# A change to a kernel

A Trainium2 kernel in raw Bass. Each change is traced through the code before it is run; then its result is given, and at the end why.

## The inputs

From the reference program:

~~~python
kernel_name = 'mk_decoder_preln_d4_seqx_r8_9bbc5f'
~~~

The reference program's inputs, by name, type and shape:

~~~text
x: float32 [8, 128, 128]
ctx_2048: float32 [8, 120, 256]
mask_BxS2_if0: int32 [8, 120]
mask_BxS2_ik0: int32 [8, 120]
L0_attn_W_Q: float32 [128, 128]
L0_attn_W_K: float32 [128, 128]
L0_attn_W_V: float32 [128, 128]
L0_attn_W_O: float32 [128, 128]
L0_xattn_W_in: float32 [128, 128]
L0_xattn_b_in: float32 [128]
L0_xattn_g_res: float32 [128]
L0_xattn_g_init: float32 [256]
L0_ffn_gate_w: float32 [128, 8]
L0_ffn_gate_b: float32 [8]
L0_ffn_w1: float32 [8, 128, 512]
L0_ffn_b1: float32 [8, 512]
L0_ffn_w2: float32 [8, 512, 128]
L0_ffn_b2: float32 [8, 128]
L1_attn_ln1_g: float32 [128]
L1_attn_ln1_b: float32 [128]
L1_attn_ln2_g: float32 [128]
L1_attn_ln2_b: float32 [128]
L1_attn_W1: float32 [128, 512]
L1_attn_b1: float32 [512]
L1_attn_W2: float32 [512, 128]
L1_attn_b2: float32 [128]
L1_xattn_b: float32 [1]
L1_ffn_router_w: float32 [8, 128]
L1_ffn_router_b: float32 [8]
L1_ffn_lang_w: float32 [4, 128]
L1_ffn_lang_b: float32 [4]
L1_ffn_w1: float32 [8, 128, 512]
L1_ffn_b1: float32 [8, 512]
L1_ffn_w2: float32 [8, 512, 128]
L1_ffn_b2: float32 [8, 128]
L2_attn_W_in: float32 [128, 512]
L2_attn_conv_w: float32 [4, 256, 256]
L2_attn_conv_b: float32 [256]
L2_attn_W_x: float32 [256, 96]
L2_attn_W_dt: float32 [64, 256]
L2_attn_b_dt: float32 [256]
L2_attn_A_log: float32 [256, 16]
L2_attn_D: float32 [256]
L2_attn_W_out: float32 [256, 128]
L2_xattn_Wq: float32 [128, 1024]
L2_xattn_Wkv: float32 [256, 2048]
L2_xattn_null_kv: float32 [2, 64]
L2_xattn_Wout: float32 [1024, 128]
L2_xattn_ln_scale: float32 [128]
L2_xattn_ln_bias: float32 [128]
L2_ffn_shared_w1: float32 [256, 128]
L2_ffn_shared_w2: float32 [128, 256]
L2_ffn_expert_w1: float32 [8, 256, 128]
L2_ffn_expert_w2: float32 [8, 128, 256]
L2_ffn_router_w: float32 [8, 128]
L2_ffn_ln_gamma: float32 [128]
L2_ffn_ln_beta: float32 [128]
L3_attn_w_qkv: float32 [128, 384]
L3_attn_w_out: float32 [128, 128]
L3_xattn_W_in: float32 [128, 128]
L3_xattn_b_in: float32 [128]
L3_xattn_g_res: float32 [128]
L3_xattn_g_init: float32 [256]
L3_ffn_Wg: float32 [128, 8]
L3_ffn_bg: float32 [8]
L3_ffn_W1: float32 [8, 128, 512]
L3_ffn_b1: float32 [8, 512]
L3_ffn_W2: float32 [8, 512, 128]
L3_ffn_b2: float32 [8, 128]
~~~

## The kernel

This version passes the check below. Parts that the changes do not touch are left out, as marked.

~~~python
from contextlib import ExitStack
import numpy as np
import concourse.bass as bass
from concourse import mybir
F32 = mybir.dt.float32
F32R = mybir.dt.float32r
BF16 = mybir.dt.bfloat16
I32 = mybir.dt.int32
U16 = mybir.dt.uint16
ACT = mybir.ActivationFunctionType
ALU = mybir.AluOpType
AX = mybir.AxisListType
P = 128
B, S, D = 8, 128, 128
TOK = B * S
M, CTX = 120, 256
LN_EPS = 1e-5
HALF = 512
DEPOOL_EPS = 0.001
NEG = -1e30
PT0, OB, MB = 4, 6, 7
# ... lines 22 to 24 left out
        self.sem, self.total = sem, 0
    def take(self, count):
        base = self.total
        self.total += count
        return Share(self.sem, base)
class Share:
    def __init__(self, sem, base):
        self.sem, self.base = sem, base
    def upto(self, n):
        return self.sem, n + self.base
class Chain:
    def __init__(self, eng, sem):
        self.eng, self.sem, self.base, self.n = eng, sem, 0, 0
# ... lines 38 to 47 left out
    def link(self, ins):
        self.step(ins)
        self.settle()
    def enter(self, i, per):
        self.base, self.n, self.i, self.per = self.base + self.n, 0, i, per
    def leave(self, trips):
        assert self.n == self.per, (self.n, self.per)
        self.base, self.n, self.i = self.base + trips * self.per, 0, None
def strided(flat, n, step, width):
    return bass.AP(tensor=flat.tensor, offset=flat.offset, ap=[flat.ap[0], [step, n], [1, width]])
def bcast(ap, axis, n):
    new = ap.unsqueeze(axis)
    shape = list(new.shape)
    shape[axis] = n
    return new.to_broadcast(shape)
class Norm:
    def __init__(self, k, src=None, again=False, eps=LN_EPS):
        self.k, self.src, self.again, self.eps = k, k.x if src is None else src, again, eps
        self.var_ready = k.sig["var_ready"].take(1)
        self.rstd_ready = k.sig["rstd_ready"].take(1)
        self.xn_ready = k.sig["xn_ready"].take(B)
# ... lines 69 to 87 left out
def token_stats(k, dve, src, bs):
    for b in bs:
        k.dchain.step(dve.bn_stats(k.bn[:, b, :], src[:, b, :]))
    k.dchain.settle()
    for b in bs:
        k.dchain.step(dve.bn_aggr(k.mv[:, b, :], k.bn[:, b, :]))
# ... lines 94 to 96 left out
        self.turned = k.sig["x_turned"].take(2)
        self.xT_ready = k.sig["xnT_ready"].take(2)
# ... lines 99 to 105 left out
    def scalar(self, act, scale=1.0, bias=0.0):
# ... lines 107 to 111 left out
class Attention:
    STEPS = 2 * B
    def __init__(self, k, norm, turn, kind, setup=None):
        self.k, self.norm, self.turn, self.kind = k, norm, turn, kind
# ... lines 116 to 120 left out
        self.T = M if kind == "context" else S
# ... lines 122 to 125 left out
        sig = k.sig
# ... lines 127 to 130 left out
        self.s_done = sig["sa_s_done"].take(n)
        self.max_ready = sig["sa_max_ready"].take(n)
        self.p_ready = sig["sa_p_ready"].take(n)
        self.pt_done = sig["sa_pt_done"].take(n)
        self.pT_ready = sig["sa_pT_ready"].take(n)
        self.av_done = sig["sa_av_done"].take(n)
        self.o_ready = sig["sa_o_ready"].take(B)
# ... lines 138 to 188 left out
    def project_values(self, pe, wv):
        k = self.k
        for b in range(B):
            m = pe.matmul(k.ps[:, 6 + b // 4, b % 4 * P:(b % 4 + 1) * P], k.xnT[:, b * P:(b + 1) * P], wv,
                          start=True, stop=True)
            if b % 4 == 3:
                m.then_inc(self.vp_done.sem, 1)
# ... lines 196 to 204 left out
    def scores(self, pe, s):
        k = self.k
        b, i, p = s // 2, s % 2, s // 2 % 2
        if i == 0:
            pe.wait_ge(*self.kv_ready.upto(b + 1))
            if s == 0 and self.proj:
                pe.wait_ge(*self.v_ready.upto(2))
        if s >= 2:
            pe.wait_ge(*self.p_ready.upto(s - 1))
        units = (2 * i, 2 * i + 1)
        out = [k.ps[:, u, :].rearrange("q (h t) -> q h t", t=P)[:, 0:self.per, 0:self.T] for u in units]
        mask = self.kind != "packed"
        for o in out if mask else ():
            if self.kind == "context":
                pe.matmul(o, k.ones, bcast(k.key_row[:, b * M:(b + 1) * M], 1, self.per), start=True, stop=False)
            else:
                pe.matmul(o, k.ident16, bcast(k.causal if self.kind == "rope" else k.band, 1, self.per),
                          start=True, stop=False)
        passes = ((k.q_high, k.kb_high), (k.q_low, k.kb_high), (k.q_high, k.kb_low))
        for j, (q, kb) in enumerate(passes):
            for u, o in zip(units, out):
                g = slice(32 * u, 32 * u + 32)
                m = pe.matmul(o, q[p][g, :], kb[p][g, 0:self.per, 0:self.T], start=not mask and j == 0, stop=j == 2)
        m.then_inc(self.s_done.sem, 1)
    def turn_weights(self, pe, s):
        k = self.k
        pe.wait_ge(*self.p_ready.upto(s + 1))
        if s == 0:
            pe.wait_ge(*self.turn.xT_ready.upto(2))
        else:
            pe.wait_ge(*self.pT_ready.upto(s))
        for j in range(self.hp):
            t = pe.transpose(k.ps[0:self.T, PT0 + j // 4, j % 4 * P:(j % 4 + 1) * P], k.pair[s % 2][:, j, 0:self.T], k.ident)
        t.then_inc(self.pt_done.sem, 1)
    def times_v(self, pe, s):
        k = self.k
        b, i = s // 2, s % 2
        pe.wait_ge(*self.pT_ready.upto(s + 1))
        if i == 0:
            pe.wait_ge(*self.vb_ready.upto(b + 1))
            pe.wait_ge(*self.o_ready.upto(b))
        if self.dh == 8:
            order = [(j, j // 2, j % 2) for j in (0, 2, 4, 6, 1, 3, 5, 7)]
        else:
            order = [(j, j, 0) for j in range(4)]
        last = 1 if self.dh == 8 else 0
        for j, g, slot in order:
            m = pe.matmul(k.ps[32 * g:32 * g + 32, OB, i * P:(i + 1) * P], k.v_block[b % 2][0:self.T, i * self.hp + j, :],
                          k.pT[s % 2][0:self.T, j, :], start=slot == 0, stop=slot == last)
        m.then_inc(self.av_done.sem, 1)
# ... lines 255 to 281 left out
        src = k.r if self.kind == "self" else k.x
# ... lines 283 to 304 left out
    def keys(self, dve):
        k = self.k
        if self.kind == "packed":
            for h in range(2):
                dve.wait_ge(*self.qk_done.upto(2 * h + 2))
                dve.tensor_copy(k.k_all[:, h * HALF:(h + 1) * HALF], k.ps[:, 2 * h + 1, :])\
                    .then_inc(self.turned_qk.sem, 2)
                if h == 0:
                    dve.wait_ge(*self.q_ready.upto(1))
                    dve.wait_ge(*self.turned_qk.upto(2))
                    self.query_key_parts(dve, k.dchain, 0)
                    self.key_blocks(dve, 0)
            return
        four = lambda v: v.rearrange("p (b t) -> p b t", t=S)
        for h in range(2):
            for j in range(2):
                q = slice((2 * j) * HALF, (2 * j + 1) * HALF)
                r = slice((2 * j + 1) * HALF, (2 * j + 2) * HALF)
                dve.wait_ge(*self.qk_done.upto(4 * h + 2 * j + 2))
                k.dchain.step(dve.tensor_tensor(four(k.terms[h][:, q]), four(k.ps[:, 4 * h + 2 * j, :]),
                                                bcast(k.cosT, 1, 4), ALU.mult))
                dve.tensor_tensor(four(k.terms[h][:, r]), four(k.ps[:, 4 * h + 2 * j + 1, :]),
                                  bcast(k.sinT, 1, 4), ALU.mult).then_inc(self.turned_qk.sem, 1)
    def maxima(self, dve, s):
        k = self.k
        i = s % 2
        dve.wait_ge(*self.s_done.upto(s + 1))
        if s >= 2:
            dve.wait_ge(*self.p_ready.upto(s - 1))
        if self.per == 4:
            src = k.ps[:, 2 * i:2 * i + 2, :].rearrange("q u (h t) -> q (u h) t", t=P)
            dst = k.nmx[i][:, 0:8]
        else:
            src = k.ps[:, 2 * i:2 * i + 2, :].rearrange("q u (h t) -> q u h t", t=P)[:, :, 0:self.per, 0:self.T]
            dst = k.nmx[i][:, 0:4].rearrange("q (u h) -> q u h", u=2)
        dve.tensor_reduce(dst, src, AX.X, ALU.max, negate=True).then_inc(self.max_ready.sem, 1)
# ... lines 341 to 354 left out
        rec = k.rec[0][:, 0:self.H]
# ... lines 356 to 431 left out
    def values_of(self, pool, b):
# ... lines 433 to 436 left out
        src = self.v[0:self.T, b, :]
# ... lines 438 to 465 left out
    def values(self, act):
        k = self.k
        for h in range(2):
            act.wait_ge(*self.vp_done.upto(h + 1))
            act.activation(k.v_tok[:, 4 * h:4 * h + 4, :], k.ps[:, 6 + h, :].rearrange("t (b n) -> t b n", b=4), ACT.Copy)\
                .then_inc(self.v_ready.sem, 1)
    def queries(self, act):
        k = self.k
        for h in range(2):
            act.wait_ge(*self.qk_done.upto(2 * h + 1))
            act.activation(k.q_all[:, h * HALF:(h + 1) * HALF], k.ps[:, 2 * h, :], ACT.Copy, scale=Q_SCALE)\
                .then_inc(self.q_ready.sem, 1)
    def weights(self, act, s):
        k = self.k
        i = s % 2
        act.wait_ge(*self.max_ready.upto(s + 1))
        if s >= 2:
            act.wait_ge(*self.pt_done.upto(s - 1))
        for j in range(self.hp):
            at = j % self.per * P
            e = act.activation(k.pair[i][:, j, 0:self.T], k.ps[:, 2 * i + j // self.per, at:at + self.T], ACT.Exp,
                               bias=k.nmx[i][:, j:j + 1])
        e.then_inc(self.p_ready.sem, 1)
    def outputs(self, act, b):
        k = self.k
        act.wait_ge(*self.av_done.upto(2 * b + 2))
        if b:
            act.wait_ge(*self.back_done.upto(b))
        act.activation(k.o_aug, k.ps[:, OB, 0:2 * P], ACT.Copy).then_inc(self.o_ready.sem, 1)
# ... lines 495 to 500 left out
class Experts:
    def __init__(self, k, norm, turn, kind):
        self.k, self.norm, self.turn, self.kind = k, norm, turn, kind
# ... lines 504 to 509 left out
        sig = k.sig
# ... lines 511 to 650 left out
    def hidden(self, act, i, ps, late=None):
        k = self.k
        for p in ps:
            for h in range(2):
                n = self.item(i, p, h)
                act.wait_ge(*self.o_done.upto(n - 1))
                for c in range(self.nf):
                    act.wait_ge(*self.h_done.upto(self.nf * n + c + 1))
                    bias, scale = 0.0, 1.0
                    if p == "shared":
                        scale = k.bit_scale[:, c:c + 1]
                    elif self.kind == "bit":
                        scale = k.bit_scale[:, bass.ds((2 * i + p) * 2 + (2 + c) if h == 0 else i * 4 + (2 * p + 2 + c), 1)]
                    elif self.kind == "dense":
                        bias = k.cols[:, k.col["dense_b1"] + c:k.col["dense_b1"] + c + 1]
                    else:
                        j = k.col[self.kind + "_b1"] + c
                        bias = k.cols[:, bass.ds((2 * i + p) * 4 + j if h == 0 else i * 8 + (4 * p + j), 1)]
# ... lines 669 to 740 left out
    def route(self, dve):
# ... lines 742 to 778 left out
        last = dve.tensor_reduce(k.rank[:, :, :], k.more[:, :, :, :], AX.X, ALU.add)
# ... lines 780 to 798 left out
    def __init__(self, k, norm, turn, w_inT, setup=None):
        self.k, self.norm, self.turn, self.w_inT, self.setup = k, norm, turn, w_inT, setup
        self.bank = 2 if setup else 0
        self.y_done = k.sig["dp_y_done"].take(2)
# ... lines 803 to 829 left out
    def __init__(self, k, gain, bias, eps=LN_EPS):
        self.k, self.gain, self.bias, self.eps = k, gain, bias, eps
        self.var_ready = k.sig["var_ready"].take(1)
        self.rstd_ready = k.sig["rstd_ready"].take(1)
# ... lines 834 to 856 left out
        self.ready = k.sig["dense_start"].take(1)
# ... lines 858 to 865 left out
class Mamba:
    N, K, C = 16, 4, 2
    def __init__(self, k, norm, turn):
        self.k, self.norm, self.turn = k, norm, turn
        sig = k.sig
# ... lines 871 to 895 left out
        self.y_done = [t(f"y_done{c}", self.N) for c in range(2)]
# ... lines 897 to 926 left out
        for bank in range(4, 8):
# ... lines 928 to 975 left out
    def scalar(self, act):
# ... lines 977 to 988 left out
        for o in range(2):
            for h in range(2):
                act.wait_ge(*self.conv_done.upto(2 * o + h + 1))
                j = k.col["conv_b"] + o
                act.activation(k.u[:, o, h * HALF:(h + 1) * HALF], k.ps[:, 2 * o + h, :], ACT.Silu,
                               bias=k.cols[:, j:j + 1]).then_inc(self.u_ready.sem, 1)
# ... lines 995 to 1009 left out
        with act.Fori(0, self.N // 2) as i:
            for q in range(2):
                n = 2 * i + q
                for c in range(2):
# ... lines 1014 to 1016 left out
                    act.activation(k.dA[c][:, :, 1:S], k.delta[:, c, :].rearrange("p (b t) -> p b t", t=S)[:, :, 1:S],
                                   ACT.Exp, scale=k.a_neg[:, bass.ds(n + 16 * c, 1)]).then_inc(self.dA_ready[c].sem, 1)
# ... lines 1019 to 1023 left out
        for c in range(2):
            act.wait_ge(*self.scanned[c].upto(self.N))
            act.activation(k.s_lasts[:, c, self.N, :], self.last_of(c), ACT.Copy).then_inc(self.lasts_ready.sem, 1)
    def last_of(self, c):
        return self.k.s[c][:, :].rearrange("p (b t) -> p b t", t=S)[:, :, S - 1]
    def vector(self, dve):
# ... lines 1030 to 1040 left out
        src = k.ps[:, 6:8, :].rearrange("p a n -> p (a n)")
# ... lines 1042 to 1046 left out
        for c in range(2):
# ... lines 1048 to 1050 left out
            dve.tensor_tensor(k.du[:, c, :], k.delta[:, c, :], k.u[:, c, :], ALU.mult).then_inc(self.du_ready.sem, 1)
# ... lines 1052 to 1058 left out
        with dve.Fori(0, self.N) as n:
            for c in range(2):
                dve.wait_ge(*self.b_done.upto(n + 1))
                dve.wait_ge(*self.scanned[c].upto(n))
                dve.tensor_tensor(k.dbu[c][:, :], k.ps[:, 0:2, :].rearrange("p a n -> p (a n)"), k.du[:, c, :],
                                  ALU.mult).then_inc(self.dbu_done.sem, 1)
# ... lines 1065 to 1067 left out
                dve.tensor_tensor_scan(k.s[c][:, :], k.dA[c][:, :, :].rearrange("p b t -> p (b t)"), k.dbu[c][:, :],
                                       0.0, ALU.mult, ALU.add).then_inc(self.scanned[c].sem, 1)
        for c in range(2):
            j = k.col["ssm_d"] + c
            dve.wait_ge(*self.y_done[c].upto(self.N))
# ... lines 1073 to 1079 left out
            dve.tensor_tensor(k.yg[:, c, :], k.yg[:, c, :], k.gate[:, c, :], ALU.mult).then_inc(self.yg_ready.sem, 1)
# ... lines 1081 to 1085 left out
    def pool(self, pool):
        k = self.k
        pool.wait_ge(*self.turn.xT_ready.upto(2))
        k.arrived(pool, "mamba")
# ... lines 1090 to 1094 left out
        with pool.Fori(0, self.N // 2) as i:
            for q in range(2):
                n = 2 * i + q
                for c in range(2):
                    pool.wait_ge(*self.scanned[c].upto(n + 1))
                    pool.wait_ge(*self.c_ready.upto(n + 1))
                    pool.wait_ge(*self.y_done[c].upto(n))
                    pool.tensor_tensor(k.sC[c][:, :], k.s[c][:, :], k.cb[q][:, :], ALU.mult)\
# ... lines 1103 to 1133 stand in the diff
        sp.dma_start(k.wv[M:M + 1, :].rearrange("o (h d) -> o h d", h=self.H), bcast(null_v, 1, self.H))\
            .then_inc(k.loads["null_v"], 16)
    def pool(self, pool):
        k = self.k
# ... lines 1138 to 1399 stand in the diff
COL = {name: sum(n for _, n in ROWS[:j]) for j, (name, _) in enumerate(ROWS)}
NROWS = sum(n for _, n in ROWS)
WIDE = ["ln1_g", "ln1_b", "ln2_g", "ln2_b", "dense_b2", "b_in0", "b_in3", "g_init0", "g_init3", "ln_scale", "ln_bias"]
LOADS = {"x": 1, "first": 1, "l0": 6, "lens": 1, "rows": len(ROWS), "routers": 3, "gates": 2, "pool_consts": 1,
         "lower": 1, "masks": 1, "selectors": 1, "ctx": 1, "keys": 2, "wide": len(WIDE) + 4, "b2": 24, "bit": 11, "l3": 2, "mamba": 6, "null_k": 2,
         "wide_cross": 3, "null_v": 1}
def constants():
# ... lines 1407 to 1409 left out
    angle = np.tile(np.concatenate([angle, angle], axis=1), (1, 16)).T
# ... lines 1411 to 1427 left out
class Setup:
# ... lines 1429 to 1465 left out
    def tensor_index(self, pe):
        k = self.k
        pe.wait_ge(*self.idx_ready.upto(1))
        pe.transpose(k.ps[0:M, 1, 0:B], k.idx[0:B, :], k.ident[0:B, 0:B]).then_inc(self.idx_turned.sem, 1)
        pe.wait_ge(*self.idxT_ready.upto(1))
        pe.wait_ge(*self.flipped.upto(1))
    def scalar_first(self, act):
        k = self.k
        for j in range(2):
# ... lines 1475 to 1479 left out
            act.activation(k.wT[:, 4 * j + a:4 * j + n, :].rearrange("p j e -> p (j e)"), k.ps[:, PT0 + j, a * P:n * P],
                           ACT.Copy).then_inc(self.w_ready.sem, 1)
# ... lines 1482 to 1485 left out
    def vector_first(self, dve):
        k, c = self.k, self.k.dchain
        dve.wait_ge(*self.w_ready.upto(1))
        for j in range(2):
            src = k.wT[:, j, :].rearrange("p (h j) -> p h j", j=8)
# ... lines 1491 to 1589 left out
    def scalar_second(self, act):
        k = self.k
        for j in range(4):
            act.wait_ge(*self.ctx_turned.upto(j + 1))
            src = k.ps[:, j % 2, :].rearrange("p (b c t) -> p c b t", b=2, c=2)[:, :, :, 0:M]
# ... lines 1595 to 1612 left out
    def filtered(self, dve, patches, gain, bias, ready):
# ... lines 1614 to 1621 left out
        dve.tensor_tensor(four(patches), four(patches), bcast(k.wide[bias][0:M], 1, B), ALU.add).then_inc(ready.sem, 1)
# ... lines 1623 to 1629 left out
class BitWeights:
# ... lines 1631 to 1635 left out
        self.turned = t("turned", 9)
        self.in_sbuf = t("in_sbuf", 9)
    def vector(self, dve):
# ... lines 1639 to 1645 left out
        dve.tensor_scalar(k.bit_mhalf[:, :], k.bit_scale[:, :], -0.5, None, ALU.mult).then_inc(self.scale_ready.sem, 1)
    def pool(self, pool):
        k, c = self.k, self.k.pchain
        pool.wait_ge(*self.scale_ready.upto(1))
        for j, (raw, n, width) in enumerate(((k.bit_raw1, 18, P), (k.bit_raw2, 9, 2 * P))):
            for t in range(n):
                q = slice(18 * j + t, 18 * j + t + 1)
                scale, times = (k.bit_scale[:, q], ALU.mult) if j else (1.0, ALU.mult)
                c.step(pool.tensor_scalar(k.bit_up[:, 0:width], raw[:, t, :], k.bit_half[:, q], scale, ALU.is_gt, times))
                c.link(pool.tensor_scalar(k.bit_down[:, 0:width], raw[:, t, :], k.bit_mhalf[:, q], scale, ALU.is_lt, times))
                last = pool.tensor_tensor(raw[:, t, :], k.bit_up[:, 0:width], k.bit_down[:, 0:width], ALU.subtract)
                if j == 1 and t == n - 1:
                    last.then_inc(self.rounded.sem, 1)
                else:
                    c.link(last)
    def tensor(self, pe):
        k = self.k
        pe.wait_ge(*self.rounded.upto(1))
        for e in range(9):
# ... lines 1665 to 1670 left out
            t.then_inc(self.turned.sem, 1)
    def scalar(self, act):
        k = self.k
        for e in range(9):
            act.wait_ge(*self.turned.upto(e + 1))
# ... lines 1676 to 1678 left out
class Arena:
    def __init__(self, tensor):
        self.tensor, self.at, self.most = tensor, 0, 0
    def take(self, *shape, dtype=F32):
        n = int(np.prod(shape))
        words = n if dtype == F32 else (n + 1) // 2
        v = self.tensor[:, self.at:self.at + words]
        if dtype == BF16:
            v = v.bitcast(BF16)
        self.at += (words + 7) // 8 * 8
        self.most = max(self.most, self.at)
        assert self.at <= self.tensor.shape[1], (self.at, self.tensor.shape)
        if len(shape) == 2:
            v = v.rearrange("p (a b) -> p a b", a=shape[0])
        elif len(shape) == 3:
            v = v.rearrange("p (a b c) -> p a b c", a=shape[0], b=shape[1])
        return v
    def rewind(self, at):
        self.at = at
# ... lines 1698 to 1724 stand in the diff
WORK_WORDS = 14848
KEEP_WORDS = 53200 - WORK_WORDS - ROUNDED_WORDS
PRESETS = 6
def decoder(nc, a, out):
    ctx = ExitStack()
    with ctx:
        k = Kit()
        k.sig = {n: Signal(ctx.enter_context(nc.semaphore(n))) for n in SIGNALS}
# ... lines 1733 to 1738 left out
        for credits in CREDITS.values():
# ... lines 1740 to 1742 left out
        keep = Arena(ctx.enter_context(nc.sbuf_tensor("keep", [P, KEEP_WORDS], F32)))
        work = Arena(ctx.enter_context(nc.sbuf_tensor("work", [P, WORK_WORDS], F32)))
        k.ps = ctx.enter_context(nc.psum_tensor("banks", [P, 8, HALF], F32))
        early = keep.take(3 * P + 6)
        k.ident, k.cosT, k.sinT = (early[:, j * P:(j + 1) * P] for j in range(3))
# ... lines 1748 to 1754 left out
        k.xnT = keep.take(TOK)
# ... lines 1756 to 1766 left out
        bias = keep.take(36)
# ... lines 1768 to 1775 left out
        k.ctx, k.ctxT = keep.take(B * CTX), keep.take(2, B * M)
# ... lines 1777 to 1790 left out
        k.wq, k.wkv, k.wout = keep.take(8 * P), keep.take(2, 2048), keep.take(8, D)
# ... lines 1792 to 1801 left out
        k.pT4 = [work.take(4, P) for _ in range(2)]
        k.pair = [k.p[0][:, 0:8, :], k.p[0][:, 8:16, :]]
        k.mx, k.nmx = ([work.take(16) for _ in range(2)] for _ in range(2))
        k.total, k.rec = ([work.take(16) for _ in range(2)] for _ in range(2))
# ... lines 1806 to 1814 left out
        k.rows, k.router_rows = k.pT4[1][:, 0, :], k.pT4[1][:, 1, :]
        k.w_flip = k.pT4[0][:, 0:2, :]
# ... lines 1817 to 1824 left out
        after_attention = work.at
        k.v_block = [work.take(16, 32) for _ in range(2)]
        k.pT = [work.take(8, P) for _ in range(2)]
        work.rewind(after_attention)
        k.hT = [work.take(4, HALF) for _ in range(2)]
        work.rewind(0)
# ... lines 1831 to 1837 stand in the diff
        at = work.at
        k.sp, s2 = work.take(2, TOK), work.take(2, TOK)
        end = work.at
        work.rewind(at)
        k.kT, k.wv = work.take(8, M + 1), work.take(16 * 64)
        work.rewind(at)
        k.upad = work.take(2, 8, 131)
        work.rewind(end)
        k.bc3 = work.take(TOK, dtype=BF16)[0:96, :]
# ... lines 1847 to 1850 left out
        k.cb = [k.xnT, k.r[:, :, :].rearrange("p b d -> p (b d)")]
        k.zeros = k.cb[1][:, 0:HALF]
# ... lines 1853 to 1884 left out
        l2_cross = WideCross(k, n9, t9)
# ... lines 1886 to 1904 left out
        def _(sp):
            issued = dict.fromkeys(LOADS, 0)
            def load(group, dst, src):
                sp.dma_start(dst, src).then_inc(k.loads[group], 16)
# ... lines 1909 to 1983 left out
        def _(pe):
# ... lines 1985 to 2017 left out
        def _(dve):
# ... lines 2019 to 2055 left out
        def _(act):
# ... lines 2057 to 2089 left out
        def _(pool):
# ... lines 2091 to 2101 left out
            n3.pool(pool)
            l1_attn.pool(pool)
            n4.pool(pool)
            l1_start.pool(pool)
            l1_after.pool(pool)
            n6.pool(pool)
            l1_cross.pool(pool)
# ... lines 2109 to 2115 stand in the diff
            n11.pool(pool)
            l2_ffn.pool(pool)
            n12.pool(pool)
            l3_attn.pool(pool)
            n13.pool(pool)
            n14.pool(pool)
# ... lines 2122 to 2133 left out
~~~

## The check

Each version is built for the chip and then run in the instruction-level simulator with its race detector on. The run must end, and the outputs must be finite and agree with the reference within bounds. A version can fail by a data race, a semaphore race, a deadlock, NaN or inf, wrong values, a read of memory that it has not written, or a refusal by the build. The simulator fills memory that was never written with NaN and refuses most reads of bytes that still belong to an earlier tile.

## Change 1, to the kernel above

~~~diff
--- before.py
+++ after.py
@@ -1103,31 +1103,31 @@
                         .then_inc(self.sc_ready[c].sem, 1)
 class WideCross:
     H, DH, T = 16, 64, M + 1
+    STEPS = 2 * B
     SHARED = 7
-    KEYS0, VALUES0, QUERIES0 = (2, 3), (6, 7), (7, 6)
+    KEYS0, VALUES0 = (2, 3), (6, 7)
     def __init__(self, k, norm, turn):
         self.k, self.norm, self.turn = k, norm, turn
         sig = k.sig
+        n = self.STEPS
         self.clear = sig["wc_clear"].take(1)
-        self.cT_ready = sig["wc_cT_ready"].take(B)
-        self.q_done = sig["wc_q_done"].take(2 * B)
-        self.k_done = sig["wc_k_done"].take(2 * B)
-        self.v_done = sig["wc_v_done"].take(2 * B)
-        self.q_ready = sig["wc_q_ready"].take(2 * B)
-        self.k_ready = sig["wc_k_ready"].take(2 * B)
-        self.v_ready = sig["wc_v_ready"].take(2 * B)
-        self.s_done = sig["at_s_done"].take(4 * B)
-        self.max_ready = sig["at_max_ready"].take(4 * B)
-        self.p_ready = sig["at_p_ready"].take(4 * B)
-        self.rec_ready = sig["at_rec_ready"].take(4 * B)
-        self.pn_ready = sig["at_pn_ready"].take(4 * B)
-        self.pt_done = sig["at_pt_done"].take(4 * B)
-        self.ptv_ready = sig["at_ptv_ready"].take(2 * B)
-        self.pta_ready = sig["at_pta_ready"].take(2 * B)
-        self.av_done = sig["wc_av_done"].take(4 * B)
-        self.o_ready = sig["wc_o_ready"].take(2 * B)
-        self.y_done = sig["at_y_done"].take(B)
-        self.y_ready = sig["at_res_done"].take(B)
+        self.q_done = sig["wc_q_done"].take(n)
+        self.k_done = sig["wc_k_done"].take(n)
+        self.v_done = sig["wc_v_done"].take(n)
+        self.q_ready = sig["wc_q_ready"].take(n)
+        self.k_ready = sig["wc_k_ready"].take(n)
+        self.v_ready = sig["wc_v_ready"].take(n)
+        self.s_done = sig["wc_s_done"].take(n)
+        self.max_ready = sig["wc_max_ready"].take(n)
+        self.p_ready = sig["wc_p_ready"].take(n)
+        self.rec_ready = sig["wc_rec_ready"].take(n)
+        self.pn_ready = sig["wc_pn_ready"].take(n)
+        self.pt_done = sig["wc_pt_done"].take(n)
+        self.pT_ready = sig["wc_pT_ready"].take(n)
+        self.av_done = sig["wc_av_done"].take(n)
+        self.o_ready = sig["wc_o_ready"].take(n)
+        self.y_done = sig["wc_y_done"].take(B)
+        self.y_ready = sig["wc_y_ready"].take(B)
     def sync(self, sp, null_v):
         k = self.k
         sp.wait_ge(*self.turn.xT_ready.upto(2))
@@ -1138,262 +1138,209 @@
         pool.wait_ge(*self.turn.xT_ready.upto(2))
         k.arrived(pool, "null_k")
         pool.tensor_copy(k.kT[:, :, M], k.null_k[:, 0:1].to_broadcast([P, 8])).then_inc(self.clear.sem, 1)
-        for u in range(4):
-            self.normalise(pool, 0, u)
-        with pool.Fori(0, B - 1) as b:
-            self.context(pool, b + 1)
-            for u in range(4):
-                self.normalise(pool, b + 1, u)
-    def context(self, pool, n):
-        k = self.k
-        if not isinstance(n, int):
-            pool.wait_ge(*self.v_done.upto(2 * n))
-        for c in range(2):
-            t = pool.tensor_copy(k.cT[:, c, :], k.ctxT[:, c, bass.ts(n, M)])
-        t.then_inc(self.cT_ready.sem, 1)
-    def normalise(self, pool, n, u):
-        k = self.k
-        pool.wait_ge(*self.rec_ready.upto(4 * n + u + 1))
-        w = k.p[0][:, 4 * u:4 * u + 4, 0:self.T]
-        pool.tensor_tensor(w, w, bcast(k.rec[0][:, 4 * u:4 * u + 4], 2, self.T), ALU.mult).then_inc(self.pn_ready.sem, 1)
+        for s in range(self.STEPS):
+            pool.wait_ge(*self.rec_ready.upto(s + 1))
+            w = k.pair[s % 2][:, :, 0:self.T]
+            pool.tensor_tensor(w, w, bcast(k.rec[s % 2][:, 0:8], 2, self.T), ALU.mult).then_inc(self.pn_ready.sem, 1)
     def tensor(self, pe):
         k = self.k
-        pe.wait_ge(*self.turn.xT_ready.upto(2))
+        pe.wait_ge(*self.turn.xT_ready.upto(1))
+        pe.wait_ge(*self.v_ready.upto(2))
+        self.queries(pe, 0)
         pe.wait_ge(*self.clear.upto(1))
-        pe.wait_ge(*self.v_ready.upto(2))
-        for h in range(2):
-            self.queries(pe, 0, h, self.QUERIES0[h])
-        for u in range(4):
-            self.scores(pe, 0, u)
-        k.arrived(pe, "null_v")
-        with pe.Fori(0, B - 1) as b:
-            self.turn_weights(pe, b, 0)
-            pe.wait_ge(*self.y_ready.upto(b))
-            self.queries(pe, b + 1, 0)
-            self.turn_weights(pe, b, 1)
-            self.times_v(pe, b, 0)
-            self.keys(pe, b + 1, 0)
-            self.turn_weights(pe, b, 2)
-            self.times_v(pe, b, 1)
-            self.scores(pe, b + 1, 0)
-            self.queries(pe, b + 1, 1)
-            self.turn_weights(pe, b, 3)
-            self.times_v(pe, b, 2)
-            self.keys(pe, b + 1, 1)
-            self.scores(pe, b + 1, 1)
-            self.times_v(pe, b, 3)
-            self.values(pe, b + 1, 0)
-            self.scores(pe, b + 1, 2)
-            self.values(pe, b + 1, 1)
-            self.scores(pe, b + 1, 3)
-            pe.wait_ge(*self.v_ready.upto(2 * b + 4))
-            self.out(pe, b)
-        last = B - 1
-        self.turn_weights(pe, last, 0)
-        self.turn_weights(pe, last, 1)
-        for u in range(4):
-            self.times_v(pe, last, u)
-            if u < 2:
-                self.turn_weights(pe, last, u + 2)
-        pe.wait_ge(*self.y_ready.upto(last))
-        self.out(pe, last)
+        for s in range(-2, self.STEPS + 2):
+            if s + 2 < self.STEPS:
+                self.scores(pe, s + 2)
+            if s >= 3 and s % 2:
+                self.out(pe, (s - 3) // 2)
+            if 0 <= s < self.STEPS:
+                self.turn_weights(pe, s, 0)
+            if s + 3 < self.STEPS:
+                self.queries(pe, s + 3)
+            if 0 <= s < self.STEPS:
+                self.turn_weights(pe, s, 1)
+            if 2 <= s + 3 < self.STEPS:
+                pe.wait_ge(*self.q_ready.upto(s + 4))
+                self.project_keys(pe, s + 3, self.SHARED)
+            if s == 1:
+                k.arrived(pe, "null_v")
+            if 1 <= s <= self.STEPS:
+                self.times_v(pe, s - 1)
+            if 2 <= s + 1 < self.STEPS:
+                pe.wait_ge(*self.k_ready.upto(min(s + 4, self.STEPS)))
+                self.project_values(pe, s + 1, self.SHARED)
     def first_keys(self, pe, h):
         k = self.k
         k.arrived(pe, "wide_cross")
-        self.project_keys(pe, 0, h, self.KEYS0[h])
+        self.project_keys(pe, h, self.KEYS0[h])
     def first_values(self, pe):
-        pe.wait_ge(*self.cT_ready.upto(1))
         for h in range(2):
             self.project_values(pe, h, self.VALUES0[h])
-    def queries(self, pe, n, h, bank=SHARED):
-        k = self.k
-        if h:
-            pe.wait_ge(*self.k_ready.upto(2 * n + 1))
+    def queries(self, pe, s):
+        k = self.k
+        b, v = s // 2, s % 2
+        if b == B // 2:
+            pe.wait_ge(*self.turn.xT_ready.upto(2))
+        if s >= 3:
+            pe.wait_ge(*self.v_ready.upto(s - 2))
+        if s >= 6 and s % 2 == 0:
+            pe.wait_ge(*self.y_ready.upto((s - 4) // 2))
         for j in range(4):
-            c = 4 * h + j
-            m = pe.matmul(k.ps[:, bank, j * P:(j + 1) * P], k.wq[:, c * P:(c + 1) * P], k.xnT[:, bass.ts(n, P)],
+            c = 4 * v + j
+            m = pe.matmul(k.ps[:, self.SHARED, j * P:(j + 1) * P], k.wq[:, c * P:(c + 1) * P], k.xnT[:, b * P:(b + 1) * P],
                           start=True, stop=True)
         m.then_inc(self.q_done.sem, 1)
-    def keys(self, pe, n, h):
-        pe.wait_ge(*self.q_ready.upto(2 * n + h + 1))
-        self.project_keys(pe, n, h, self.SHARED)
-    def project_keys(self, pe, n, h, bank):
-        k = self.k
+    def project_keys(self, pe, s, bank):
+        k = self.k
+        b, v = s // 2, s % 2
         for j in range(4):
-            c = 4 * h + j
+            c = 4 * v + j
             for e in range(2):
                 m = pe.matmul(k.ps[:, bank, j * P:j * P + M], k.wkv[:, e, c * P:(c + 1) * P],
-                              k.ctxT[:, e, bass.ts(n, M)], start=e == 0, stop=e == 1)
+                              k.ctxT[:, e, b * M:(b + 1) * M], start=e == 0, stop=e == 1)
         m.then_inc(self.k_done.sem, 1)
-    def values(self, pe, n, h):
-        pe.wait_ge(*self.cT_ready.upto(n + 1))
-        if h:
-            pe.wait_ge(*self.v_ready.upto(2 * n + 1))
-        else:
-            pe.wait_ge(*self.k_ready.upto(2 * n + 2))
-        self.project_values(pe, h, self.SHARED)
-    def project_values(self, pe, h, bank):
-        k = self.k
+    def project_values(self, pe, s, bank):
+        k = self.k
+        b, v = s // 2, s % 2
         for e in range(2):
-            m = pe.matmul(k.ps[0:M, bank, :], k.cT[:, e, :], k.wkv[:, e, 1024 + h * HALF:1024 + (h + 1) * HALF],
-                          start=e == 0, stop=e == 1)
+            m = pe.matmul(k.ps[0:M, bank, :], k.ctxT[:, e, b * M:(b + 1) * M],
+                          k.wkv[:, e, 1024 + v * HALF:1024 + (v + 1) * HALF], start=e == 0, stop=e == 1)
         m.then_inc(self.v_done.sem, 1)
-    def scores(self, pe, n, u):
-        k = self.k
-        if u % 2 == 0:
-            pe.wait_ge(*self.q_ready.upto(2 * n + u // 2 + 1))
-            pe.wait_ge(*self.k_ready.upto(2 * n + u // 2 + 1))
-        pe.wait_ge(*self.p_ready.upto(0 if isinstance(n, int) else 4 * n + (u - 3)))
-        r = slice(64 * (u % 2), 64 * (u % 2) + 64)
+    def scores(self, pe, s):
+        k = self.k
+        v = s % 2
+        pe.wait_ge(*self.q_ready.upto(s + 1))
+        pe.wait_ge(*self.k_ready.upto(s + 1))
+        if s >= 2:
+            pe.wait_ge(*self.p_ready.upto(s - 1))
         for j in range(4):
-            c = 4 * (u // 2) + j
-            m = pe.matmul(k.ps[:, u, j * P:j * P + self.T], k.qT[r, c, :], k.kT[r, c, :], start=True, stop=True)
+            for r in range(2):
+                rows, c = slice(64 * r, 64 * r + 64), 4 * v + j
+                m = pe.matmul(k.ps[:, 2 * v + r, j * P:j * P + self.T], k.qT[rows, c, :], k.kT[rows, c, :],
+                              start=True, stop=True)
         m.then_inc(self.s_done.sem, 1)
-    def turn_weights(self, pe, b, u):
-        k = self.k
-        pe.wait_ge(*self.pn_ready.upto(4 * b + u + 1))
-        ready = self.pta_ready if u % 2 else self.ptv_ready
-        pe.wait_ge(*ready.upto(2 * b + u // 2))
+    def turn_weights(self, pe, s, r):
+        k = self.k
+        if r == 0:
+            pe.wait_ge(*self.pn_ready.upto(s + 1))
+            if s:
+                pe.wait_ge(*self.pT_ready.upto(s))
+        for j in range(4 * r, 4 * r + 4):
+            t = pe.transpose(k.ps[0:self.T, PT0 + r, j % 4 * P:(j % 4 + 1) * P], k.pair[s % 2][:, j, 0:self.T], k.ident)
+        if r:
+            t.then_inc(self.pt_done.sem, 1)
+    def times_v(self, pe, s):
+        k = self.k
+        v = s % 2
+        pe.wait_ge(*self.pT_ready.upto(s + 1))
+        pe.wait_ge(*self.v_ready.upto(s + 1))
+        if s:
+            pe.wait_ge(*self.o_ready.upto(s))
         for j in range(4):
-            t = pe.transpose(k.ps[0:self.T, PT0 + u % 2, j * P:(j + 1) * P], k.p[0][:, 4 * u + j, 0:self.T], k.ident)
-        t.then_inc(self.pt_done.sem, 1)
-    def times_v(self, pe, b, u):
-        k = self.k
-        ready = self.pta_ready if u % 2 else self.ptv_ready
-        pe.wait_ge(*ready.upto(2 * b + u // 2 + 1))
-        if u == 0:
-            pe.wait_ge(*self.v_ready.upto(2 * b + 2))
-        if u % 2 == 0:
-            pe.wait_ge(*self.o_ready.upto(2 * b + u // 2))
-        r = u % 2
-        for j in range(4):
-            h = 2 * (4 * (u // 2) + j) + r
-            m = pe.matmul(k.ps[64 * r:64 * r + 64, OB, j * P:(j + 1) * P], k.wv[0:self.T, h * self.DH:(h + 1) * self.DH],
-                          k.pT4[r][0:self.T, j, :], start=True, stop=True)
+            for r in range(2):
+                h = 2 * (4 * v + j) + r
+                m = pe.matmul(k.ps[64 * r:64 * r + 64, OB, j * P:(j + 1) * P], k.wv[0:self.T, h * self.DH:(h + 1) * self.DH],
+                              k.wpT[s % 2][0:self.T, 4 * r + j, :], start=True, stop=True)
         m.then_inc(self.av_done.sem, 1)
     def out(self, pe, b):
         k = self.k
         pe.wait_ge(*self.o_ready.upto(2 * b + 2))
+        pe.wait_ge(*self.v_ready.upto(min(2 * b + 4, self.STEPS)))
         for c in range(8):
             m = pe.matmul(k.ps[:, self.SHARED, 0:P], k.woT[:, c, :], k.wout[:, c, :], start=c == 0, stop=c == 7)
         m.then_inc(self.y_done.sem, 1)
     def vector(self, dve):
-        k, c = self.k, self.k.dchain
-        for h in range(2):
-            self.queries_in(dve, 0, h, self.QUERIES0[h])
-        for u in range(4):
-            self.maxima(dve, 0, u)
-            if u:
-                self.sums(dve, 0, u - 1)
-        with dve.Fori(0, B - 1) as b:
-            c.enter(b, 4 + 4)
-            self.turned_even(dve, b, 0)
-            self.sums(dve, b, 3)
-            self.queries_in(dve, b + 1, 0)
-            self.turned_even(dve, b, 2)
-            self.maxima(dve, b + 1, 0)
-            self.queries_in(dve, b + 1, 1)
-            self.sums(dve, b + 1, 0)
-            self.maxima(dve, b + 1, 1)
-            self.maxima(dve, b + 1, 2)
-            self.sums(dve, b + 1, 1)
-            self.maxima(dve, b + 1, 3)
-            self.sums(dve, b + 1, 2)
-            self.collect(dve, b)
-        c.leave(B - 1)
-        last = B - 1
-        self.sums(dve, last, 3)
-        self.turned_even(dve, last, 0)
-        self.turned_even(dve, last, 2)
-        dve.wait_ge(*self.y_ready.upto(last))
-        token_stats(k, dve, k.r, range(last))
-        self.collect(dve, last)
+        k = self.k
+        self.queries_in(dve, 0)
+        for s in range(-2, self.STEPS + 2):
+            if s + 2 < self.STEPS:
+                self.maxima(dve, s + 2)
+            if s >= 3 and s % 2:
+                self.collect(dve, (s - 3) // 2)
+            if s + 3 < self.STEPS:
+                self.queries_in(dve, s + 3)
+            if 0 <= s < self.STEPS:
+                self.turned(dve, s)
+            if s + 2 < self.STEPS:
+                self.sums(dve, s + 2)
+            if s >= 4 and s % 2 == 0:
+                b = (s - 4) // 2
+                dve.wait_ge(*self.y_ready.upto(b + 1))
+                token_stats(k, dve, k.r, (b,))
         dve.wait_ge(*self.y_ready.upto(B))
-        token_stats(k, dve, k.r, range(last, B))
-    def queries_in(self, dve, n, h, bank=SHARED):
-        k = self.k
-        dve.wait_ge(*self.q_done.upto(2 * n + h + 1))
-        dve.tensor_copy(k.qT[:, 4 * h:4 * h + 4, :].rearrange("p c t -> p (c t)"), k.ps[:, bank, :])\
-            .then_inc(self.q_ready.sem, 1)
-    def maxima(self, dve, n, u):
-        k = self.k
-        dve.wait_ge(*self.s_done.upto(4 * n + u + 1))
-        hs = slice(4 * u, 4 * u + 4)
-        src = k.ps[:, u, :].rearrange("q (h t) -> q h t", t=P)[:, :, 0:self.T]
-        k.dchain.link(dve.tensor_reduce(k.mx[0][:, hs], src, AX.X, ALU.max))
-        dve.tensor_scalar(k.nmx[0][:, hs], k.mx[0][:, hs], -0.125, None, ALU.mult).then_inc(self.max_ready.sem, 1)
-    def sums(self, dve, n, u):
-        k = self.k
-        dve.wait_ge(*self.p_ready.upto(4 * n + u + 1))
-        hs = slice(4 * u, 4 * u + 4)
-        k.dchain.link(dve.tensor_reduce(k.total[0][:, hs], k.p[0][:, hs, 0:self.T], AX.X, ALU.add))
-        dve.reciprocal(k.rec[0][:, hs], k.total[0][:, hs]).then_inc(self.rec_ready.sem, 1)
-    def turned_even(self, dve, b, u):
-        k = self.k
-        dve.wait_ge(*self.pt_done.upto(4 * b + u + 1))
-        if u:
-            dve.wait_ge(*self.av_done.upto(4 * b + u - 1))
-        dve.tensor_copy(k.pT4[0][0:self.T, :, :].rearrange("t h q -> t (h q)"), k.ps[0:self.T, PT0, :])\
-            .then_inc(self.ptv_ready.sem, 1)
+        token_stats(k, dve, k.r, (B - 1,))
+    def queries_in(self, dve, s):
+        k = self.k
+        v = s % 2
+        dve.wait_ge(*self.q_done.upto(s + 1))
+        dve.tensor_scalar(k.qT[:, 4 * v:4 * v + 4, :].rearrange("p c t -> p (c t)"), k.ps[:, self.SHARED, :], 0.125, None,
+                          ALU.mult).then_inc(self.q_ready.sem, 1)
+    def maxima(self, dve, s):
+        k = self.k
+        v = s % 2
+        dve.wait_ge(*self.s_done.upto(s + 1))
+        src = k.ps[:, 2 * v:2 * v + 2, :].rearrange("q u (h t) -> q (u h) t", t=P)[:, :, 0:self.T]
+        dve.tensor_reduce(k.nmx[v][:, 0:8], src, AX.X, ALU.max, negate=True).then_inc(self.max_ready.sem, 1)
+    def sums(self, dve, s):
+        k = self.k
+        v = s % 2
+        dve.wait_ge(*self.p_ready.upto(s + 1))
+        k.dchain.link(dve.tensor_reduce(k.total[v][:, 0:8], k.pair[v][:, :, 0:self.T], AX.X, ALU.add))
+        dve.reciprocal(k.rec[v][:, 0:8], k.total[v][:, 0:8]).then_inc(self.rec_ready.sem, 1)
+    def turned(self, dve, s):
+        k = self.k
+        dve.wait_ge(*self.pt_done.upto(s + 1))
+        if s >= 2:
+            dve.wait_ge(*self.av_done.upto(s - 1))
+        dve.tensor_copy(k.wpT[s % 2][0:self.T, :, :].rearrange("t h q -> t (h q)"),
+                        k.ps[0:self.T, PT0:PT0 + 2, :].rearrange("t u n -> t (u n)")).then_inc(self.pT_ready.sem, 1)
     def collect(self, dve, b):
         k = self.k
         dve.wait_ge(*self.y_done.upto(b + 1))
-        dve.tensor_copy(k.r[:, bass.ds(b, 1), :].rearrange("q o d -> q (o d)"), k.ps[:, self.SHARED, 0:P])\
-            .then_inc(self.y_ready.sem, 1)
+        dve.tensor_copy(k.r[:, b, :], k.ps[:, self.SHARED, 0:P]).then_inc(self.y_ready.sem, 1)
     def scalar_first(self, act):
         for h in range(2):
-            self.keys_in(act, 0, h, self.KEYS0[h])
+            self.keys_in(act, h, self.KEYS0[h])
         for h in range(2):
-            self.values_in(act, 0, h, self.VALUES0[h])
+            self.values_in(act, h, self.VALUES0[h])
     def scalar(self, act):
-        for u in range(4):
-            self.weights(act, 0, u)
-        with act.Fori(0, B - 1) as b:
-            self.turned_odd(act, b, 1)
-            self.keys_in(act, b + 1, 0)
-            self.outputs(act, b, 0)
-            self.weights(act, b + 1, 0)
-            self.turned_odd(act, b, 3)
-            self.keys_in(act, b + 1, 1)
-            self.weights(act, b + 1, 1)
-            self.values_in(act, b + 1, 0)
-            self.outputs(act, b, 1)
-            self.weights(act, b + 1, 2)
-            self.values_in(act, b + 1, 1)
-            self.weights(act, b + 1, 3)
-        last = B - 1
-        self.turned_odd(act, last, 1)
-        self.outputs(act, last, 0)
-        self.turned_odd(act, last, 3)
-        self.outputs(act, last, 1)
-    def keys_in(self, act, n, h, bank=SHARED):
-        k = self.k
-        act.wait_ge(*self.k_done.upto(2 * n + h + 1))
-        act.activation(k.kT[:, 4 * h:4 * h + 4, 0:M], k.ps[:, bank, :].rearrange("p (c t) -> p c t", t=P)[:, :, 0:M],
+        for s in range(-2, self.STEPS + 2):
+            if s + 2 < self.STEPS:
+                self.weights(act, s + 2)
+            if 2 <= s + 3 < self.STEPS:
+                self.keys_in(act, s + 3, self.SHARED)
+            if 1 <= s <= self.STEPS:
+                self.outputs(act, s - 1)
+            if 2 <= s + 1 < self.STEPS:
+                self.values_in(act, s + 1, self.SHARED)
+    def keys_in(self, act, s, bank):
+        k = self.k
+        v = s % 2
+        act.wait_ge(*self.k_done.upto(s + 1))
+        act.activation(k.kT[:, 4 * v:4 * v + 4, 0:M], k.ps[:, bank, :].rearrange("p (c t) -> p c t", t=P)[:, :, 0:M],
                        ACT.Copy).then_inc(self.k_ready.sem, 1)
-    def values_in(self, act, n, h, bank=SHARED):
-        k = self.k
-        act.wait_ge(*self.v_done.upto(2 * n + h + 1))
-        act.activation(k.wv[0:M, h * HALF:(h + 1) * HALF], k.ps[0:M, bank, :], ACT.Copy).then_inc(self.v_ready.sem, 1)
-    def weights(self, act, n, u):
-        k = self.k
-        act.wait_ge(*self.max_ready.upto(4 * n + u + 1))
-        for j in range(4):
-            h = 4 * u + j
-            e = act.activation(k.p[0][:, h, 0:self.T], k.ps[:, u, j * P:j * P + self.T], ACT.Exp,
-                               bias=k.nmx[0][:, h:h + 1], scale=0.125)
+    def values_in(self, act, s, bank):
+        k = self.k
+        v = s % 2
+        act.wait_ge(*self.v_done.upto(s + 1))
+        act.activation(k.wv[0:M, v * HALF:(v + 1) * HALF], k.ps[0:M, bank, :], ACT.Copy).then_inc(self.v_ready.sem, 1)
+    def weights(self, act, s):
+        k = self.k
+        v = s % 2
+        act.wait_ge(*self.max_ready.upto(s + 1))
+        if s >= 2:
+            act.wait_ge(*self.pt_done.upto(s - 1))
+        for u in range(8):
+            e = act.activation(k.pair[v][:, u, 0:self.T], k.ps[:, 2 * v + u // 4, u % 4 * P:u % 4 * P + self.T], ACT.Exp,
+                               bias=k.nmx[v][:, u:u + 1])
         e.then_inc(self.p_ready.sem, 1)
-    def turned_odd(self, act, b, u):
-        k = self.k
-        act.wait_ge(*self.pt_done.upto(4 * b + u + 1))
-        if u > 1:
-            act.wait_ge(*self.av_done.upto(4 * b + u - 1))
-        act.activation(k.pT4[1][0:self.T, :, :].rearrange("t h q -> t (h q)"), k.ps[0:self.T, PT0 + 1, :], ACT.Copy)\
-            .then_inc(self.pta_ready.sem, 1)
-    def outputs(self, act, b, h):
-        k = self.k
-        act.wait_ge(*self.av_done.upto(4 * b + 2 * h + 2))
-        act.activation(k.woT[:, 4 * h:4 * h + 4, :].rearrange("p c t -> p (c t)"), k.ps[:, OB, :], ACT.Copy)\
+    def outputs(self, act, s):
+        k = self.k
+        v = s % 2
+        act.wait_ge(*self.av_done.upto(s + 1))
+        if s >= 2:
+            act.wait_ge(*self.y_done.upto(s // 2))
+        act.activation(k.woT[:, 4 * v:4 * v + 4, :].rearrange("p c t -> p (c t)"), k.ps[:, OB, :], ACT.Copy)\
             .then_inc(self.o_ready.sem, 1)
 ROWS = [("relu_b1", 32), ("gelu_b1", 32), ("gate_b1", 32), ("dense_b1", 4), ("g_res0", 1), ("g_res3", 1),
         ("gamma", 1), ("beta", 1), ("conv_b", 2), ("b_dt", 2), ("ssm_d", 2), ("ln1_g", 1), ("ln1_b", 1)]
@@ -1698,27 +1645,26 @@
 class Kit:
     def arrived(self, eng, group):
         eng.wait_ge(self.loads[group], 16 * LOADS[group])
-SIGNALS = """at_vb_ready at_rec_ready at_pn_ready at_vp_done at_qk_done at_turned_qk at_q_ready wc_clear var_ready rstd_ready
-xn_ready x_turned xnT_ready at_kv_ready at_v_ready at_s_done at_max_ready at_p_ready at_pt_done at_ptv_ready
-at_pta_ready at_clear sa_s_done sa_max_ready sa_p_ready sa_pt_done sa_pT_ready sa_av_done sa_o_ready
-sa_back_done sa_on_ready sa_res_done sa_ot_done sa_y_done at_oT_ready at_y_done at_res_done ff_h_done ff_h_ready ff_o_done ff_acc_done
+SIGNALS = """at_vb_ready at_vp_done at_qk_done at_turned_qk at_q_ready wc_clear var_ready rstd_ready
+xn_ready x_turned xnT_ready at_kv_ready at_v_ready
+at_clear sa_s_done sa_max_ready sa_p_ready sa_pt_done sa_pT_ready sa_av_done sa_o_ready
+sa_back_done sa_on_ready sa_res_done sa_ot_done sa_y_done at_oT_ready ff_h_done ff_h_ready ff_o_done ff_acc_done
 ff_router_done ff_w_ready ff_w_turned ff_wT_ready ff_b2_done ff_l_ready ff_e_ready ff_x_split ff_w1_split0
 ff_w1_split1 dp_y_done an_bias_in dense_start mb_in_done mb_u_in mb_gate_ready mb_conv_done mb_u_ready
 mb_dl_done mb_dl_ready mb_bc_done mb_bc_ready mb_bc_rounded mb_dt_done mb_z_ready mb_lg_ready mb_du_ready
 mb_a_exp mb_started mb_pad_ready mb_b_done mb_c_done mb_c_ready mb_dA_ready0 mb_dA_ready1 mb_dbu_done
 mb_scanned0 mb_scanned1 mb_sc_ready0 mb_sc_ready1 mb_y_done0 mb_y_done1 mb_lasts_ready mb_yg_ready mb_out_done
-wc_q_done wc_k_done wc_k_ready wc_av_done wc_o_ready wc_cT_ready wc_v_done wc_q_ready wc_v_ready su_w_turned
+wc_s_done wc_max_ready wc_p_ready wc_rec_ready wc_pn_ready wc_pt_done wc_pT_ready wc_y_done wc_y_ready
+wc_q_done wc_k_done wc_k_ready wc_av_done wc_o_ready wc_v_done wc_q_ready wc_v_ready su_w_turned
 su_w_ready su_flipped su_small_turned su_small_ready su_idx_ready su_idx_turned su_idxT_ready su_edges_ready
 su_count_done su_edge_ready su_plug_done su_plug_ready su_pick_ready su_pick_turned su_pickT_ready su_ctx_turned
 su_ctxT_ready su_ms_ready su_ctxn_ready su_spread_done su_patches0_ready su_patches3_ready su_pooled_done
 su_keyrow su_pooled_ready bw_scale_ready bw_rounded bw_turned bw_in_sbuf""".split()
 CREDITS = {
-    "tensor": {"ff_o_done": 2, "at_s_done": 1, "at_pt_done": 5,
-               "at_y_done": 1, "mb_y_done0": 1, "mb_y_done1": 1, "wc_av_done": 1},
-    "scalar": {"ff_h_ready": 4, "at_p_ready": 1, "at_pta_ready": 1, "mb_c_ready": 1,
-               "wc_o_ready": 1},
-    "vector": {"ff_acc_done": 1, "at_ptv_ready": 1, "at_res_done": 1,
-               "mb_dbu_done": 1, "mb_scanned0": 1, "mb_scanned1": 1},
+    "tensor": {"ff_o_done": 2, "mb_y_done0": 1, "mb_y_done1": 1, },
+    "scalar": {"ff_h_ready": 4, "mb_c_ready": 1,
+               },
+    "vector": {"ff_acc_done": 1, "mb_dbu_done": 1, "mb_scanned0": 1, "mb_scanned1": 1},
     "pool": {"mb_sc_ready0": 1, "mb_sc_ready1": 1},
 }
 ROUNDED_WORDS = 9 * 256 + 5 * 512
@@ -1831,7 +1777,8 @@
         k.more, k.same, k.rank, k.wT_route = work.take(B, 8, 8), work.take(B, 8, 8), work.take(B, 8), work.take(P)
         k.bit_up, k.bit_down = work.take(2 * P), work.take(2 * P)
         work.rewind(at)
-        k.cT, k.qT, k.woT = work.take(2, M), work.take(8, P), work.take(8, P)
+        k.qT, k.woT = work.take(8, P), work.take(8, P)
+        k.wpT = [work.take(8, P) for _ in range(2)]
         work.rewind(0)
         k.gate, k.u = work.take(2, TOK), work.take(2, TOK)
         k.delta, k.du, k_sC = work.take(2, TOK), work.take(2, TOK), work.take(2, TOK)
@@ -2109,7 +2056,6 @@
             n7.pool(pool)
             n8.pool(pool)
             l2_mamba.pool(pool)
-            l2_cross.context(pool, 0)
             n9.pool(pool)
             l2_cross.pool(pool)
             l2_after.pool(pool)
~~~

### Trace

1. Hunks in order.
- `WideCross.__init__`: 16 steps of eight heads replace 32 units. The counters move to `wc_*` names, and `cT_ready` and `QUERIES0` go.
- `pool`: `context` is dropped and the normalisation runs on `k.pair[s % 2]`.
- `tensor`: a flat loop over s from -2 to 17. `SHARED` (bank 7) carries queries, keys, values and out. Scores use banks 0-3, transposes banks 4-5, and `OB` is bank 6.
- `project_values` reads `ctxT` directly.
- `vector`: the 0.125 scale moves into `queries_in`; there are `negate` maxima, one `turned` for both transpose banks, and per-batch stats.
- `scalar`: follows the same steps, and `outputs` waits on `y_done`.
- `SIGNALS` and `CREDITS` drop the old names.
- The work arena loses `cT` and gains `wpT`; the call `l2_cross.context(pool, 0)` goes.

2. Start of the loop. PE waits `v_ready.upto(2)`, so bank 7 is free of first values, and issues `queries(0)`. At s=-2, `scores(0)` waits `q_ready` 1 and `k_ready` 1, then `queries(1)` reuses bank 7 after `queries_in(0)` has read it. At s=-1, `scores(1)` waits `q_ready` 2, then `queries(2)` goes out, then `project_keys(2)` after `q_ready.upto(3)`. Every bank 7 change of hands so far is covered.

3. `qT`, `kT` and score banks. Does `queries_in(2)` overwrite `qT[0:4]` under `scores(0)`? It waits `q_done` 3, whose matmul follows `scores(0)` on PE, and the tensor engine page of the Trainium skill states that matmuls complete in program order. `keys_in(2)` is covered the same way by `k_done` 3. `scores(2)` rewrites banks 0-1 only after `p_ready.upto(1)`, which follows the maxima and the exponentials. The two row halves of a score use different banks (`2 * v + r`), so the row-tile conflict in the PSUM page does not arise.

4. A middle trip, s=3. PE runs `scores(5)` (`k_ready` 6), then `out(0)`, which waits `o_ready` 2 and `v_ready.upto(4)`, so `values_in(3)` has emptied bank 7. `queries(6)` waits `v_ready.upto(4)` and, being even and at least 6, `y_ready.upto(1)`, so `collect(0)` has emptied the out result. `project_keys(6)` waits `q_ready` 7. `times_v(2)` follows. `project_values(4)` waits `k_ready.upto(7)`. At s=4, `queries(7)` waits `v_ready.upto(5)`. Two releases of bank 7 therefore live in `queries`: that of out, and that of the values issued on the preceding trip.

5. Does anything replace those waits where `s + 3 < self.STEPS` is false, from s=13 on? At s=11, `out(4)` is followed by `queries(14)` with `y_ready.upto((14 - 4) // 2)`, which is 5; covered. At s=12, `queries(15)` waits `v_ready.upto(13)`, `project_keys(15)` waits `q_ready` 16, and `project_values(13)` waits `k_ready.upto(16)`.

At s=13, PE does `scores(15)`, then `out(5)` after `v_ready.upto(14)`, writing bank 7 columns 0-127. There is no query or key projection now. The waits left before `project_values(14)` are:
- `turn_weights(13, 0)`: `pn_ready` 14, from `sums(13)` in DVE trip 11, and `pT_ready` 13, from `turned(12)` in DVE trip 12;
- `times_v(12)`: `pT_ready` 13, `v_ready` 13, `o_ready` 12;
- `k_ready.upto(min(17, 16))`, already met at `scores(15)`.

`collect(5)` is in DVE trip 13, after `maxima(15)`, and only then does DVE reach `turned(13)`. None of the listed increments follows `collect(5)`. So `project_values(14)` writes bank 7, partitions 0-119, columns 0-511, while `dve.tensor_copy(k.r[:, b, :], k.ps[:, self.SHARED, 0:P])` may still be reading it.

6. Could ACT carry the order? `o_ready` 12 is `outputs(11)` in ACT trip 12. Its `y_done.upto(11 // 2)` is `y_done` 5, an out completion, not a collect, and not batch 5. `v_ready` 13 is from `values_in(12)`, trip 11. Nothing closes it.

7. The other half, at s=14. `project_values(15)` reuses bank 7 after `project_values(14)`. Waits before it: `pn_ready` 15, `pT_ready` 14, `times_v(13)` with `v_ready.upto(14)` and `o_ready.upto(13)`, and `k_ready` 16. Freeing the bank needs `v_ready` 15, that is `values_in(14)`, which ACT runs at the end of trip 13, after `outputs(12)`, the source of `o_ready` 13. `pT_ready` 14 is `turned(13)`, on DVE. So the second write is also unordered with the ACT read of bank 7. The old loop body ordered this pair with `v_ready.upto(2 * n + 1)` inside `values`; that wait has gone.

8. The last trips. At s=15, `out(6)` waits `v_ready.upto(16)`, safe against values. At s=17, `out(7)` follows `out(6)` into bank 7: `turn_weights(15)` at s=15 waits only `pT_ready` 15, and `times_v(15)` at s=16 waits `pT_ready` 16, from `turned(15)` in DVE trip 15, after `collect(6)`. That one is ordered.

9. Deadlock? DVE trip s runs maxima(s+2), collect, queries_in(s+3), turned(s), sums(s+2), matching PE's order of scores, out, queries, turns. `outputs(2)` needs `y_done` 1, and PE issues `out(0)` before `times_v(2)` in trip 3. `out(0)` needs `outputs(1)` and `values_in(3)`, both in ACT trip 2. `weights(s+2)` needs `pt_done` s+1 from PE trip s, whose earlier waits are on increments of ACT trip s-1 or before. No cycle appears.

10. Remaining buffers. `wpT[s % 2]` is rewritten after `av_done.upto(s - 1)`, which covers `times_v(s - 2)`. `wv` halves: `values_in(2)` waits `v_done` 3, whose matmul follows `times_v(0)`. `woT` is held by `y_done`. `rec` is rewritten behind `p_ready` s+3, which follows `pt_done` s+1 and so the Pool multiply. The scale is applied once, to `qT`, and the null key is multiplied by that same `qT`; values agree. The `at` under `wpT` is set in left-out lines, so its overlap with `kT` and `wv` cannot be formed.

11. Weighing. The main trips are ordered, and the drain of the pipeline loses the bank 7 releases carried by `queries`. The earlier fault is `project_values(14)` against `collect(5)` at s=13; the next is `project_values(15)` against `values_in(14)`. Real timing may often let the reader finish first, but no semaphore orders either pair, on any schedule, and the PSUM page calls for a guard by bank and quadrant. The forecast is a race report on bank 7 in the tail, ahead of any wrong value.

Verdict before the run: it fails with a data race (chance of passing: 5 in 100).

### Result

The version failed with a data race.

~~~text
PsumBankConflict: PSUM bank conflict (core 0): PE WRITE(banks) and the earlier DVE READ(banks) both use PSUM bank 7, partitions 0-31, and nothing orders them: the earlier instruction is DVE instruction #903 and engine PE is only synchronized with DVE instructions through #897.
Prior Instruction I-6776 : DVE TensorCopy wait:S[wc_y_done]>=6 out=[dt.float32@keep_set+5384:[[33488, 128], [1, 128]]] in=[dt.float32@banks_set+3584:[[4096, 128], [1, 128]]]  update:S[wc_y_ready]++1
Current Instruction I-3796 :  PE Matmult wait:S[wc_k_ready]>=16 out=[dt.float32@banks_set+3584:[[4096, 120], [1, 512]]] in=[dt.float32@keep_set+29200:[[33488, 128], [1, 512]], dt.float32@keep_set+15848:[[33488, 128], [1, 120]]] start_tensor_calc=True stop_tensor_calc=False tile_size=(128, 128) tile_position=(0, 0) 
~~~

## Trying a fix

Step 5 found it: I-6776, waiting `wc_y_done` >= 6, is `collect(5)`; I-3796, waiting `wc_k_ready` >= 16, is `project_values(14)`, both on bank 7. A repair can supply `y_ready` 6 there, plus `v_ready` 15 before `project_values(15)`, the twin gap of step 7.

~~~diff
--- before.py
+++ after.py
@@ -1169,4 +1169,6 @@
             if 2 <= s + 1 < self.STEPS:
                 pe.wait_ge(*self.k_ready.upto(min(s + 4, self.STEPS)))
+                pe.wait_ge(*self.v_ready.upto(s + 1))
+                pe.wait_ge(*self.y_ready.upto(max(0, (s - 1) // 2)))
                 self.project_values(pe, s + 1, self.SHARED)
     def first_keys(self, pe, h):
~~~

At s=13 PE now waits `y_ready` 6 and at s=14 `v_ready` 15, so both bank 7 readers finish first; in earlier trips `queries` already implies these counts. No deadlock appears: `out(5)` precedes the first wait, and `values_in(14)` needs only `out(5)`, `times_v(12)` and `project_values(14)`. Later increments follow each wait. The remaining risk is a fault beyond s=13 that the first report hid, in the hand-over to the next layer or in left-out lines. Chance of passing: 84 in 100.

The patched version passed the check.

The pass confirms that the added waits order both tail pairs and bring no deadlock; no chip ran it. The `v_ready` wait was not tested alone, so the need for it rests on the code. "needs only `out(5)`, `times_v(12)` and `project_values(14)`" is false: ACT first runs `weights(15)`, which needs `scores(15)` and `turn_weights(13)`; both are issued earlier. The patch cures the fault and gives up no permissible overlap; up to s=12 its waits are redundant.

## Why change 1 failed

The rule comes from the PSUM page of the Trainium skill: PE and VectorE may not use one bank and quadrant at the same time, and the software must order them with semaphores.

The old kernel put `y_ready.upto(b)` before the next `queries`, and after its last `out` no projection followed.

A chip is exposed too: the page reports `PSUM_COLLISION` with wrong reads for such overlap, and the matmul may overwrite `out(5)` before it is copied (not run).

The trace in hindsight. The forecast before the run was right. Step 5 decided it, and step 6 ruled out an order carried by ACT.

Step 8 is false in one phrase: `turn_weights(15)` "waits only `pT_ready` 15". It also waits `pn_ready.upto(16)`. That follows `sums(15)` in DVE trip 13, so the conclusion about `out(7)` stands, through `pT_ready` 16.

The second fault of step 7 recounts correctly, but no run reported it. The patched version does not have it. Step 10 left the arena overlap under `wpT` open on left-out lines; the message does not settle it, and the passing run reported no fault there.

To carry over. When a pipelined loop is unrolled and its stages share one PSUM bank, recount the waits in the drain trips: a release of the bank that lives inside a stage skipped by `s + 3 < self.STEPS` disappears, and a wait clamped with `min` may already be met.
